# A change to a kernel

A Trainium2 kernel in raw Bass for eight cores. Each change is traced through the code before it is run; then its result is given, and at the end why.

## The inputs

From the reference program:

~~~python
kernel_name = 'mk_seq_preln_d1_jaxref_2048_41bc7e'
def setup_inputs(seed: int = 0):
    np.random.seed(seed)
    _w = jnp.asarray
    def _L0_attn_setup():
        import jax, jax.numpy as jnp
        import numpy as np
        B, S, DIM = (2, 2048, 2048)
        H, HD = (16, 128)
        WIN = 512
        ROPE_BASE = 10000.0
        INIT_STD = 0.02
        def _rope(x, cos, sin):
            x1 = x[..., 0::2]
            x2 = x[..., 1::2]
            c = cos[None, None]
            s = sin[None, None]
            r1 = x1 * c - x2 * s
            r2 = x1 * s + x2 * c
            return jnp.stack([r1, r2], axis=-1).reshape(x.shape)
        key = jax.random.key(seed)
        ks = jax.random.split(key, 5)
        x = jax.random.normal(ks[0], (B, S, DIM), dtype=jnp.float32)
        Wq = jax.random.normal(ks[1], (DIM, DIM), dtype=jnp.float32) * INIT_STD
        Wk = jax.random.normal(ks[2], (DIM, DIM), dtype=jnp.float32) * INIT_STD
        Wv = jax.random.normal(ks[3], (DIM, DIM), dtype=jnp.float32) * INIT_STD
        Wo = jax.random.normal(ks[4], (DIM, DIM), dtype=jnp.float32) * INIT_STD
        return {'x': x, 'Wq': Wq, 'Wk': Wk, 'Wv': Wv, 'Wo': Wo}
    _L0_attn_in = _L0_attn_setup()
    def _L0_ffn_setup():
        import jax, jax.numpy as jnp
        import numpy as np
        key = jax.random.key(seed)
        k1, k2, k3, k4, k5 = jax.random.split(key, 5)
        B, L, H, N = (2, 2048, 2048, 8192)
        x = jax.random.normal(k1, (B, L, H), dtype=jnp.float32)
        W0 = jax.random.normal(k2, (N, H), dtype=jnp.float32) * (1.0 / np.sqrt(H))
        bias0 = jax.random.normal(k3, (N,), dtype=jnp.float32) * 0.02
        W1 = jax.random.normal(k4, (H, N), dtype=jnp.float32) * (1.0 / np.sqrt(N))
        bias1 = jax.random.normal(k5, (H,), dtype=jnp.float32) * 0.02
        return {'x': x, 'W0': W0, 'bias0': bias0, 'W1': W1, 'bias1': bias1}
    _L0_ffn_in = _L0_ffn_setup()
    _d = {
        "L0_attn_x": _L0_attn_in["x"],
        "L0_attn_Wq": _L0_attn_in["Wq"],
        "L0_attn_Wk": _L0_attn_in["Wk"],
        "L0_attn_Wv": _L0_attn_in["Wv"],
        "L0_attn_Wo": _L0_attn_in["Wo"],
        "L0_ffn_W0": _L0_ffn_in["W0"],
        "L0_ffn_bias0": _L0_ffn_in["bias0"],
        "L0_ffn_W1": _L0_ffn_in["W1"],
        "L0_ffn_bias1": _L0_ffn_in["bias1"],
    }
    _x0 = _d["L0_attn_x"]
    _d["L0_attn_x"] = jax.random.normal(jax.random.fold_in(jax.random.key(seed), 1), (2, 8192, 2048), dtype=_x0.dtype)
    del _x0
    return _d
~~~

## The kernel

This version passes the check below. Parts that the changes do not touch are left out, as marked.

~~~python
import numpy as np
import ml_dtypes
from contextlib import ExitStack
import concourse.bass as bass
import concourse.mybir as mybir
from concourse.bass_utils import run_bass_kernel_spmd
F32 = mybir.dt.float32
BF16 = mybir.dt.bfloat16
AF = mybir.ActivationFunctionType
OP = mybir.AluOpType
BF = ml_dtypes.bfloat16
B, S, D, H, HD, WIN = 2, 8192, 2048, 16, 128, 512
TOWN = 2048
CTX = TOWN + WIN
DFF = 8192
SCALE = float(HD) ** -0.5
NEGM = -1.0e9
EPS = 1e-5
NU = 8
NT1 = CTX // 128
NT2 = TOWN // 128
NPROJ = 28 * NU
NITEM = NPROJ + 4 * NT2
NSTEP = 32 * NU
NGRP = NSTEP // 4
WR1 = 8
WR2 = 5
NKC, NVC, NQC = 6, 6, 4
KB = 1024
def proj_items():
    items = []
    for u in range(NU):
        for b in range(5):
            items += [("K", u, b, 0), ("K", u, b, 1), ("V", u, b, 0), ("V", u, b, 1)]
            if b:
                items += [("Q", u, b, 0), ("Q", u, b, 1)]
    for t in range(NT2):
        items += [("Y", t, fc, 0) for fc in range(4)]
    return items
ITEMS = proj_items()
ITEM_AT = {it: k for k, it in enumerate(ITEMS)}
LAST_OF_BLOCK = {(u, b): max(k for k, it in enumerate(ITEMS[:NPROJ]) if it[1:3] == (u, b))
                 for u in range(NU) for b in range(5)}
ROPES = [k for k, it in enumerate(ITEMS) if it[0] in "KQ"]
ROPE_NO = {k: r for r, k in enumerate(ROPES)}
VS = [k for k, it in enumerate(ITEMS) if it[0] == "V"]
V_NO = {k: r for r, k in enumerate(VS)}
DREL = [k for k, it in enumerate(ITEMS) if it[0] != "V"]
DREL_NO = {k: r for r, k in enumerate(DREL)}
def step_of(i):
    u, r = divmod(i, 32)
    qb, r = divmod(r, 8)
    hh, qc = divmod(r, 4)
    return u, qb, hh, qc
def last_step(u, qb):
    return (u * 4 + qb) * 8 + 7
def step_slot(i):
    u, r = divmod(i, 32)
    if u == 0:
        pos = 23 + r * 23 / 32
    elif u == 1:
        pos = 46 + r * 6 / 8
    else:
        pos = 28 * u + 14 + r * 7 / 8
    return int(4 * pos)
def ln_slot(t):
    b, j = divmod(t, 4)
    return (2, 6, 10, 13)[j] if b == 1 else 16 + 24 * (b - 2) + 6 * j + 1
def plan():
    at = {}
    for i in range(NSTEP):
        h = step_slot(i)
        assert h not in at
        at[h] = i
    for d in range(4):
        at[step_slot(NSTEP - 1) + 4 * (d + 1)] = NSTEP + d
    lns = {ln_slot(t): t for t in range(4, NT1)}
    lds = {ln_slot(t) + 2: t for t in range(4, NT1)}
    ev = [("X", t) for t in range(4)] + [("TB", 0), ("TB", 1), ("LS", 0)]
    for t in range(4):
        ev += [("LC", t), ("X", t + 4)]
        if t:
            ev.append(("LD", t - 1))
        ev += [("LS", t + 1), ("LT", t)]
    ev += [("LD", 3), ("LC", 4), ("X", 8), ("LS", 5)]
    blocks = {4 * LAST_OF_BLOCK[(u, b)] + 4: 5 * u + b for u in range(NU) for b in range(5)}
    turn = {}
    for h in range(4 * NITEM):
        k, q = divmod(h, 4)
        i = at.get(h)
        if q == 0 and k:
            ev.append(("RA", k - 1))
        if h in lds:
            ev.append(("LD", lds[h]))
        if i is not None:
            if i < NSTEP:
                ev.append(("S", i))
            if 1 <= i <= NSTEP:
                ev.append(("E", i - 1))
        if q == 0 and k >= 2 and ITEMS[k - 2][0] in "KQ":
            ev.append(("RD", k - 2))
        if q == 0 and k and ITEMS[k - 1][0] == "Y":
            ev.append(("RD", k - 1))
            if ITEMS[k - 1][2] == 3:
                ev.append(("LA", ITEMS[k - 1][1]))
        if i is not None:
            if i >= 7 and (i - 7) % 4 == 0:
                ev.append(("O", (i - 7) // 4))
            if 2 <= i <= NSTEP + 1:
                ev.append(("N", i - 2))
            if 3 <= i <= NSTEP + 2:
                turn[h + 1] = i - 3
        if h in lns:
            t = lns[h]
            ev.append(("LT", t))
            if t + 1 < NT1:
                ev.append(("LC", t + 1))
            if t + 2 < NT1:
                ev.append(("LS", t + 2))
            if t + 5 < NT1:
                ev.append(("X", t + 5))
            if t + 1 == NT1 - 1:
                ev.append(("MSK", 0))
        if h in blocks and blocks[h] + 2 < 5 * NU:
            ev.append(("TB", blocks[h] + 2))
        ev.append(("P", k, q))
        if h in turn:
            ev.append(("T", turn[h]))
        if ITEMS[k][0] == "Y" and q == 3:
            w = k - NPROJ
            if w % 4 == 1 and w >= 5:
                ev.append(("T2", (w - 5) // 4, 0))
            if w % 4 == 2 and w >= 6:
                ev.append(("T2", (w - 6) // 4, 1))
    ev += [("RD", NITEM - 1), ("LA", NT2 - 1), ("F1", 0, 0), ("T2", NT2 - 1, 0),
           ("F1", 0, 1), ("T2", NT2 - 1, 1)]
# ... lines 137 to 141 left out
PLAN = plan()
T_USE = {}
# ... lines 144 to 146 left out
def evicted(k):
    if ITEMS[k][0] == "V":
        return "sVev", V_NO[k] + 1
    return "sDrel", DREL_NO[k] + 1
def f2_order():
    order = [(t, n) for t in range(8) for n in range(8)]
    order += [(t, n) for n in range(8, 56) for t in range(8)]
    order += [(t, n) for t in range(8) for n in range(56, 64)]
    return order
F2_ORDER = f2_order()
def f2_piece_end(fc_no, q):
    if q >= 14:
        return "sF2", 8 * fc_no + 8
    return "sW1", 13 * fc_no + max(q, 1)
def ring2(j):
    half, r = divmod(j, 128)
    if r < 64:
        return half, "w0", r, 0
    return half, "w1", (r - 64) // 16, (r - 64) % 16
def ring2_end(j):
    half, kind, a, q = ring2(j)
    if kind == "w0":
        return "sF1", 64 * half + a + 1
    return f2_piece_end(4 * half + a, q)
def build_nc():
    nc = bass.Bass("TRN2", target_bir_lowering=False, dynamic_dma_scratch_size=16384)
    def dram_in(name, shape, dtype=F32):
        return nc.dram_tensor(name, shape, dtype, kind="ExternalInput").ap()
# ... lines 175 to 184 left out
    o_sp = nc.dram_tensor("o_sp", [4, 128, 8192], BF16, kind="Internal").ap()
    y_sp = nc.dram_tensor("y_sp", [TOWN, D], F32, kind="Internal").ap()
    l2_sp = nc.dram_tensor("l2_sp", [2, 128, 8, 2048], BF16, kind="Internal").ap()
    out = nc.dram_tensor("out", [TOWN, D], F32, kind="ExternalOutput").ap()
    base = (nc.sbuf_base + 63) // 64 * 64
    def sb(name, cols, dtype, kb):
        return nc.alloc_sbuf_tensor_at(name, [128, cols], dtype, offset=base + int(kb * KB))
    ln1T = [sb(f"ln1T{b}", 8192, BF16, 16 * b) for b in range(5)]
    wr = [sb(f"wr{j}", 2048, BF16, 80 + 4 * j) for j in range(WR1)]
    kc = [sb(f"kc{j}", 1024, BF16, 112 + 2 * j) for j in range(NKC)]
# ... lines 195 to 204 left out
    tt2 = [sb(f"tt2{j}", 512, BF16, 186 + j) for j in range(2)]
    xb = [sb("xb0", D, F32, 188), sb("xb1", D, F32, 196),
          sb("xb2", D, F32, 144), sb("xb3", D, F32, 152)]
    lnb = [sb(f"lnb{j}", D, BF16, 160 + 4 * j) for j in range(2)]
    wo = [sb(f"wo{j}", 8192, BF16, 16 * j) for j in range(4)]
    oT = [sb("oT0", 8192, BF16, 188), sb("oT1", 8192, BF16, 64)]
    yt = [sb(f"yt{j}", D, F32, 80 + 8 * j) for j in range(3)]
    l2s = [sb(f"l2s{j}", D, BF16, 104 + 4 * j) for j in range(2)]
    ln2b = [sb(f"ln2b{j}", D, BF16, 172 + 4 * j) for j in range(2)]
    wf = [sb(f"wf{j}", 2048, BF16, 112 + 4 * j) for j in range(WR2)]
    l2T = sb("l2T", 8 * 2048, BF16, 140)
    g = [sb(f"g{n}", 1024, BF16, 2 * n if n < 56 else 188 + 2 * (n - 56)) for n in range(64)]
    b1t = sb("b1t", D, F32, 132)
    yb = [sb(f"yb{j}", 512, F32, 172 + 2 * j) for j in range(8)]
    idm = sb("idm_s", 128, BF16, 204)
    bias0 = sb("bias0_s", 64, F32, 204.25)
    eps_t = sb("eps_t", 1, F32, 204.5)
    stats = sb("stats", 48, F32, 204.5625)
    aggr = sb("aggr", 8, F32, 204.8125)
    nmean = sb("nmean", 4, F32, 204.875)
    rstdl = sb("rstdl", 4, F32, 204.9375)
    rstd = sb("rstd", 4, F32, 205)
    nmr = sb("nmr", 4, F32, 205.0625)
    mneg = sb("mneg", 8, F32, 205.125)
    sums = sb("sums", 8, F32, 205.1875)
    rec = sb("rec", 8, F32, 205.25)
    ctx = ExitStack()
    with ctx:
        e = ctx.enter_context
        psA = e(nc.psum_tensor("psA", [128, 1024], F32))
        psB = e(nc.psum_tensor("psB", [128, 1024], F32))
        psS = e(nc.psum_tensor("psS", [128, 1024], F32))
        psTO = e(nc.psum_tensor("psTO", [128, 1024], F32))
        wide = [psA, psB, psS, psTO]
        psS16 = psS.bitcast(BF16)
        psT16 = psTO.bitcast(BF16)
        def bank(n):
            return wide[n // 2][:, (n % 2) * 512:(n % 2) * 512 + 512]
        names = (["sIdm", "sB0", "sMsk", "sSt", "sAl", "sLn", "sLT", "sLda", "sLdb",
                  "sP", "sVev", "sDrel", "sE2", "sRp", "sKQ", "sS", "sMka", "sTtr", "sE", "sRec",
                  "sNrm", "sT", "sTc", "sO", "sOe", "sYa", "sYs", "sLa2", "sF1", "sGel",
                  "sF2", "sW1", "sFe", "sB1", "sBd", "sL2ld"]
                 + [f"sX{j}" for j in range(4)] + [f"sTab{j}" for j in range(2)]
                 + [f"sWr{j}" for j in range(WR1)] + [f"sWf{j}" for j in range(WR2)]
                 + [f"sWo{j}" for j in range(4)] + [f"sOst{j}" for j in range(2)]
                 + [f"sOT{j}" for j in range(2)] + [f"sXy{j}" for j in range(3)]
                 + [f"sYst{j}" for j in range(3)] + [f"sL2s{j}" for j in range(2)]
                 + [f"sYb{j}" for j in range(8)] + [f"sOut{j}" for j in range(8)])
        sem = {n: e(nc.semaphore(n)) for n in names}
        def chunk_end(u, b):
            return last_step(u, min(b, 3))
        with nc.Block() as blk:
            @blk.gpsimd
            def _(p):
                for j in range(6 * NU):
                    u, r = divmod(j, 6)
                    if 1 <= j <= 7:
                        p.wait_ge(sem["sSt"], (2, 3, 3, 5, 6, 14, 14)[j - 1])
                    if j >= WR1:
                        uo, ro = divmod(j - WR1, 6)
                        kind = ("K", "K", "V", "V", "Q", "Q")[ro]
                        which = (0, 1, 1, 1, 0, 1)[ro]
                        p.wait_ge(sem["sP"], ITEM_AT[(kind, uo, 4, which)] + 1)
                    p.dma_start(wr[j % WR1][:], wqkv[j, :, :]).then_inc(sem[f"sWr{j % WR1}"], 16)
                for fc in range(4):
                    p.wait_ge(sem["sP"], LAST_OF_BLOCK[(NU - 1, fc)] + 1)
                    for q in range(4):
                        p.dma_start(wo[fc][:, q * 2048:(q + 1) * 2048],
                                    wo_r[4 * fc + q, :, :]).then_inc(sem[f"sWo{fc}"], 16)
                p.wait_ge(sem["sO"], NGRP)
                for j in range(256):
                    half, kind, a, q = ring2(j)
                    if j >= WR2:
                        name, value = ring2_end(j - WR2)
                        p.wait_ge(sem[name], value)
                    src = w0_r[a, :, :] if kind == "w0" else w1_r[16 * a + q, :, :]
                    p.dma_start(wf[j % WR2][:], src).then_inc(sem[f"sWf{j % WR2}"], 16)
            @blk.sync
            def _(s):
                s.dma_start(idm[:], idm_in).then_inc(sem["sIdm"], 16)
                yload = [0]
                def ost_done(grp):
                    for j in range(2):
                        n = (grp - j) // 2 + 1
                        if n > 0:
                            s.wait_ge(sem[f"sOst{j}"], 16 * n)
                def load_yb(ei):
                    half, r = divmod(ei, 32)
                    fc, t = divmod(r, 8)
                    if ei >= 8:
                        s.wait_ge(sem[f"sOut{t}"], 16 * (ei // 8))
                    row = (half * 8 + t) * 128
                    s.dma_start(yb[t][:], y_sp[row:row + 128, fc * 512:(fc + 1) * 512]
                                ).then_inc(sem[f"sYb{t}"], 16)
                for ev in PLAN:
                    if ev[0] == "X":
                        t = ev[1]
                        if t >= 4:
                            s.wait_ge(sem["sLn"], t - 3)
                        s.dma_start(xb[t % 4][:], x_ctx[t * 128:(t + 1) * 128, :]
                                    ).then_inc(sem[f"sX{t % 4}"], 16)
                    elif ev[0] == "TB":
                        n = ev[1]
                        if n >= 2:
# ... lines 309 to 313 left out
                    elif ev[0] == "MSK":
                        s.wait_ge(sem["sLn"], NT1 - 1)
                        s.dma_start(msk[:], msk_in).then_inc(sem["sMsk"], 16)
                        s.dma_start(bias0[:], bias0_t).then_inc(sem["sB0"], 16)
                    elif ev[0] == "O":
                        gi = ev[1]
# ... lines 320 to 374 left out
                        s.wait_ge(sem["sTc"], T_USE[("T2", t, 1)] + 1)
                        s.dma_start(l2_sp[t // 8, :, t % 8, :], l2s[t % 2][:]
                                    ).then_inc(sem[f"sL2s{t % 2}"], 16)
                    elif ev[0] == "F1":
                        if ev[1:] == (0, 60):
                            s.wait_ge(sem["sTc"], len(T_USE))
                            for j in range(3):
                                s.wait_ge(sem[f"sYst{j}"], 16 * ((NT2 - 1 - j) // 3 + 1))
                            for ei in range(8):
                                load_yb(ei)
                    elif ev[0] == "F2":
                        half, fc = ev[1:]
                        if half == 0 and fc == 0:
                            s.wait_ge(sem["sL2s0"], 16 * 8)
                            s.wait_ge(sem["sL2s1"], 16 * 8)
                            s.wait_ge(sem["sF1"], 64)
                            s.dma_start(l2T[:].rearrange("p (t f) -> p t f", t=8), l2_sp[1, :, :, :]
                                        ).then_inc(sem["sL2ld"], 16)
                        for t in range(8):
                            ei = 32 * half + 8 * fc + t
                            row = (half * 8 + t) * 128
                            s.wait_ge(sem["sFe"], ei + 1)
                            s.dma_start(out[row:row + 128, fc * 512:(fc + 1) * 512],
                                        yb[t][:]).then_inc(sem[f"sOut{t}"], 16)
                        if 4 * half + fc < 7:
                            for t in range(8):
                                load_yb(32 * half + 8 * fc + 8 + t)
                for t in range(8):
                    s.wait_ge(sem[f"sOut{t}"], 16 * 8)
            @blk.tensor
            def _(tn):
                tn.wait_ge(sem["sIdm"], 16)
                for ev in PLAN:
                    if ev[0] == "LT":
                        t = ev[1]
                        tn.wait_ge(sem["sLn"], t + 1)
                        if t >= 2:
                            tn.wait_ge(sem["sLda"], t - 1)
                            tn.wait_ge(sem["sLdb"], t - 1)
                        pt = (psS16, psT16)[t % 2]
                        for ic in range(16):
                            ins = tn.transpose(pt[:, ic * 128:(ic + 1) * 128],
                                               lnb[t % 2][:, ic * 128:(ic + 1) * 128], idm[:])
                        ins.then_inc(sem["sLT"], 1)
                    elif ev[0] == "P":
                        k, q = ev[1:]
                        kind, u, b, x = ITEMS[k]
                        pb = bank(k % 4)
                        if q == 0:
                            if k >= 4:
                                name, value = evicted(k - 4)
                                tn.wait_ge(sem[name], value)
                            if kind in "KVQ":
                                if u == 0 and kind == "K" and x == 0:
                                    tn.wait_ge(sem["sLda"], 4 * (b + 1))
                                    tn.wait_ge(sem["sLdb"], 4 * (b + 1))
                                if (kind == "K" and b == 0) or (kind == "Q" and b == 1):
                                    j = 6 * u + x + (4 if kind == "Q" else 0)
                                    tn.wait_ge(sem[f"sWr{j % WR1}"], 16 * (j // WR1 + 1))
                                if kind == "V" and b == 0 and x == 0:
                                    for j in (6 * u + 2, 6 * u + 3):
                                        tn.wait_ge(sem[f"sWr{j % WR1}"], 16 * (j // WR1 + 1))
                            else:
                                if u == 0:
                                    tn.wait_ge(sem[f"sWo{b}"], 64)
                                if u % 4 == 0 and b == 0:
                                    tn.wait_ge(sem[f"sOT{(u // 4) % 2}"], 16 * (u // 8 + 1))
                        if kind in "KQ":
                            w = wr[(6 * u + x + (4 if kind == "Q" else 0)) % WR1]
                            for i in range(4 * q, 4 * q + 4):
                                ins = tn.matmul(pb, w[:, i * 128:(i + 1) * 128],
                                                ln1T[b][:, i * 512:(i + 1) * 512],
                                                start=(i == 0), stop=(i == 15))
                        elif kind == "V":
                            half, i0 = q // 2, q % 2 * 8
                            tt = 2 * x + half
                            pv = pb[:, half * 256:half * 256 + 256]
                            w = wr[(6 * u + 2 + i0 // 8) % WR1]
                            for i in range(i0, i0 + 8):
                                ins = tn.matmul(pv, ln1T[b][:, i * 512 + tt * 128:
                                                            i * 512 + (tt + 1) * 128],
                                                w[:, (i % 8) * 256:(i % 8 + 1) * 256],
                                                start=(i == 0), stop=(i == 15))
                        else:
                            ob = oT[(u // 4) % 2]
                            for h in range(4 * q, 4 * q + 4):
                                ins = tn.matmul(pb, ob[:, h * 512 + (u % 4) * 128:
                                                       h * 512 + (u % 4 + 1) * 128],
                                                wo[b][:, h * 512:(h + 1) * 512],
                                                start=(h == 0), stop=(h == 15))
                        if q == 3:
                            ins.then_inc(sem["sP"], 1)
                    elif ev[0] == "S":
                        i = ev[1]
                        u, qb, hh, qc = step_of(i)
                        if hh == 0 and qc == 0:
                            lastk = ITEM_AT[("Q", u, qb + 1, 1)]
                            tn.wait_ge(sem["sKQ"], ROPE_NO[lastk] + 1)
                        if i:
                            tn.wait_ge(sem["sTtr"], i)
                        else:
                            tn.wait_ge(sem["sLda"], NT1)
                            tn.wait_ge(sem["sLdb"], NT1)
                        qt = qc_[(4 * u + qb) % NQC][:, hh * 512 + qc * 128:hh * 512 + (qc + 1) * 128]
                        k0 = kc[(5 * u + qb) % NKC]
                        k1 = kc[(5 * u + qb + 1) % NKC]
                        n0 = 512 - qc * 128
                        cuts = sorted({0, n0, 512, 640})
                        for lo, hi in zip(cuts[:-1], cuts[1:]):
                            kt, c0 = (k0, hh * 512 + qc * 128) if lo < n0 else (k1, hh * 512 - n0)
                            ins = tn.matmul(psS[:, lo:hi], qt, kt[:, c0 + lo:c0 + hi],
                                            start=True, stop=True)
                        ins.then_inc(sem["sS"], 1)
                    elif ev[0] == "T":
                        i = ev[1]
                        n = T_USE[ev]
                        tn.wait_ge(sem["sNrm"], i + 1)
                        if n:
                            tn.wait_ge(sem["sTc"], n)
                        for j in range(5):
                            ins = tn.transpose(psT16[:, j * 128:(j + 1) * 128],
                                               pex[i % 4][:, j * 128:(j + 1) * 128], idm[:])
                        ins.then_inc(sem["sT"], 1)
                    elif ev[0] == "O":
                        gi = ev[1]
                        u, qb, hh, _q = step_of(4 * gi)
                        tn.wait_ge(sem["sTc"], T_USE[("T", 4 * gi + 3)] + 1)
                        tn.wait_ge(sem["sVev"], V_NO[ITEM_AT[("V", u, qb + 1, 1)]] + 1)
                        if gi:
                            tn.wait_ge(sem["sOe"], gi)
                        for n, jc in enumerate((3, 4, 0, 1, 2, 5, 6, 7)):
                            lo, hi = max(0, jc - 4), min(3, jc)
                            vt = vc[(5 * u + qb + jc // 4) % NVC][
                                :, (jc % 4) * 256 + hh * 128:(jc % 4) * 256 + (hh + 1) * 128]
                            off = lo * 640 + (jc - lo) * 128
                            cnt = hi - lo + 1
                            if cnt == 1:
                                src = pT[gi % 2][:, off:off + 128]
                            else:
                                src = pT[gi % 2][:, off:off + cnt * 512].rearrange(
                                    "p (q c) -> p q c", c=512)[:, :, 0:128]
# ... lines 516 to 529 left out
                    elif ev[0] == "F1":
# ... lines 531 to 540 left out
                        elif half == 1 and n < 2:
                            tn.wait_ge(sem["sFe"], 24 + 2 * n + 2)
                        else:
                            tn.wait_ge(sem["sGel"], 64 * half + n - 1)
                        lv = l2T[:].rearrange("p (t i c) -> p t i c", t=8, i=16)
# ... lines 546 to 549 left out
                                                lv[:, 4 * c:4 * c + 4, i, :],
                                                start=(i == 0), stop=(i == 15))
                        ins.then_inc(sem["sF1"], 1)
                    elif ev[0] == "F2":
                        half, fc = ev[1:]
                        fn = 4 * half + fc
                        j0 = 128 * half + 64 + 16 * fc
                        asked = set()
                        for t, n in F2_ORDER:
                            j = j0 + n // 4
                            if j not in asked:
                                asked.add(j)
                                tn.wait_ge(sem[f"sWf{j % WR2}"], 16 * (j // WR2 + 1))
                            if n == 0:
                                if fc:
                                    tn.wait_ge(sem["sFe"], 8 * fn - 8 + t + 1)
                                elif half == 0 and t >= 4:
                                    tn.wait_ge(sem["sGel"], 63 + (t - 4) // 2)
                                elif half == 1 and t >= 4:
                                    tn.wait_ge(sem["sGel"], 127 + (t - 4) // 2)
                                elif half == 1:
                                    tn.wait_ge(sem["sFe"], 28 + t + 1)
                            if fc == 0:
                                if t == 0 and 0 < n < 56:
                                    tn.wait_ge(sem["sGel"], 64 * half + n + 1)
                                elif t == 0:
                                    tn.wait_ge(sem["sGel"], 64 * half + n + 1)
                            bk = (t + 4) % 8 if half == 0 else t
                            ins = tn.matmul(bank(bk), g[n][:, t * 128:(t + 1) * 128],
                                            wf[j % WR2][:, (n % 4) * 512:(n % 4 + 1) * 512],
                                            start=(n == 0), stop=(n == 63))
                            if n == 63:
                                ins.then_inc(sem["sF2"], 1)
                            elif t == 7 and n % 4 == 3 and 7 <= n < 56:
                                ins.then_inc(sem["sW1"], 1)
            @blk.scalar
            def _(sc):
                al = [0]
                def rstd_chain(t, done, src, dst, free):
                    j = t % 4
                    sc.wait_ge(sem[done[0]], done[1])
                    sc.activation(rstdl[:, j:j + 1], aggr[:, 2 * j + 1:2 * j + 2], AF.Ln,
                                  bias=eps_t[:]).then_inc(sem["sAl"], 1)
                    al[0] += 1
                    sc.wait_ge(sem["sAl"], al[0])
                    sc.activation(rstd[:, j:j + 1], rstdl[:, j:j + 1], AF.Exp,
                                  scale=-0.5).then_inc(sem["sAl"], 1)
                    al[0] += 1
                    sc.wait_ge(sem["sAl"], al[0])
                    sc.activation(nmr[:, j:j + 1], nmean[:, j:j + 1], AF.Identity,
                                  scale=rstd[:, j:j + 1]).then_inc(sem["sAl"], 1)
                    al[0] += 1
                    sc.wait_ge(sem["sAl"], al[0])
                    if free is not None:
                        sc.wait_ge(sem[free[0]], free[1])
                    return sc.activation(dst[:], src[:], AF.Identity, scale=rstd[:, j:j + 1],
                                         bias=nmr[:, j:j + 1])
                for ev in PLAN:
                    if ev[0] == "LC":
                        t = ev[1]
                        ins = rstd_chain(t, ("sSt", t + 1), xb[t % 4], lnb[t % 2],
                                         ("sLT", t - 1) if t >= 2 else None)
                        ins.then_inc(sem["sLn"], 1)
                    elif ev[0] == "LD":
                        t = ev[1]
                        sc.wait_ge(sem["sLT"], t + 1)
                        dst = ln1T[t // 4][:].rearrange("p (i s) -> p i s", i=16)[
                            :, 8:16, (t % 4) * 128:(t % 4 + 1) * 128]
                        pt = (psS16, psT16)[t % 2]
                        sc.copy(dst, pt[:, 1024:2048].rearrange("p (i s) -> p i s", i=8)
                                ).then_inc(sem["sLdb"], 1)
                    elif ev[0] == "RA":
                        k = ev[1]
                        kind, u, b, x = ITEMS[k]
                        pb = bank(k % 4)
                        if kind == "Y":
                            continue
                        sc.wait_ge(sem["sP"], k + 1)
                        if kind in "KQ":
                            r = ROPE_NO[k]
                            if r >= 2:
                                sc.wait_ge(sem["sRp"], r - 1)
                            pr = wide[(k % 4) // 2]
                            c0 = (k % 2) * 512
                            sc.copy(e2[r % 2][0:64, :], pr[64:128, c0:c0 + 512])
                            sc.copy(e2[r % 2][64:128, :], pr[0:64, c0:c0 + 512]
                                    ).then_inc(sem["sE2"], 1)
                        else:
                            c = 5 * u + b
                            if c >= NVC:
                                uo, bo = divmod(c - NVC, 5)
                                sc.wait_ge(sem["sO"], chunk_end(uo, bo) // 4 + 1)
                            sc.copy(vc[c % NVC][:, x * 512:(x + 1) * 512], pb
                                    ).then_inc(sem["sVev"], 1)
                    elif ev[0] == "E":
                        i = ev[1]
                        sc.wait_ge(sem["sTtr"], i + 1)
                        if i >= 4:
                            sc.wait_ge(sem["sT"], T_USE[("T", i - 4)] + 1)
                        sc.activation(pex[i % 4][:], sneg[i % 2][:], AF.Exp,
                                      bias=mneg[:, i % 8:i % 8 + 1], scale=-1.0,
                                      accum_out=sums[:, i % 8:i % 8 + 1]
                                      ).then_inc(sem["sE"], 1)
                    elif ev[0] == "T":
                        i = ev[1]
                        gi, qc = divmod(i, 4)
                        if gi >= 2 and qc == 0:
                            sc.wait_ge(sem["sO"], gi - 1)
                        sc.wait_ge(sem["sT"], T_USE[ev] + 1)
                        sc.copy(pT[gi % 2][:, qc * 640:(qc + 1) * 640], psT16[:, 0:640]
                                ).then_inc(sem["sTc"], 1)
                    elif ev[0] == "O":
                        gi = ev[1]
                        sc.wait_ge(sem["sO"], gi + 1)
                        if gi >= 2:
                            sc.wait_ge(sem[f"sOst{gi % 2}"], 16 * (gi // 2))
                        sc.copy(ost[gi % 2][:], psTO[:, 512:1024]).then_inc(sem["sOe"], 1)
                    elif ev[0] == "LA":
                        t = ev[1]
                        free = ("sT", T_USE[("T2", t - 2, 1)] + 1) if t >= 2 else None
                        ins = rstd_chain(t, ("sYs", t + 1), yt[t % 3], ln2b[t % 2], free)
                        ins.then_inc(sem["sLa2"], 1)
                    elif ev[0] == "F1":
                        half, n = ev[1:]
                        if half == 0 and n == 0:
                            sc.wait_ge(sem["sB0"], 16)
                        if half == 0 and n == 40:
                            for j in range(3):
                                sc.wait_ge(sem[f"sYst{j}"], 16 * ((NT2 - 1 - j) // 3 + 1))
                            for j in range(2):
                                sc.wait_ge(sem[f"sL2s{j}"], 16 * 8)
                        sc.wait_ge(sem["sF1"], 64 * half + n + 1)
                        sc.activation(g[n][:], wide[2 * half + n % 2][:], AF.Gelu,
                                      bias=bias0[:, n:n + 1]).then_inc(sem["sGel"], 1)
            @blk.vector
            def _(v):
                v.memset(eps_t[:], EPS)
                nst = [0]
                for ev in PLAN:
                    if ev[0] == "LS":
                        t = ev[1]
                        j = t % 4
                        v.wait_ge(sem[f"sX{j}"], 16 * (t // 4 + 1))
                        so = (t % 2) * 24
                        for q in range(4):
                            ins = v.bn_stats(stats[:, so + 6 * q:so + 6 * q + 6],
                                             xb[j][:, q * 512:(q + 1) * 512])
                        ins.then_inc(sem["sRec"], 1)
                        nst[0] += 1
                        v.wait_ge(sem["sRec"], nst[0])
                        v.bn_aggr(aggr[:, 2 * j:2 * j + 2], stats[:, so:so + 24]
                                  ).then_inc(sem["sRec"], 1)
                        nst[0] += 1
                        v.wait_ge(sem["sRec"], nst[0])
                        v.tensor_scalar(nmean[:, j:j + 1], aggr[:, 2 * j:2 * j + 1], -1.0, None,
                                        OP.mult).then_inc(sem["sSt"], 1)
                    elif ev[0] == "LD":
                        t = ev[1]
                        v.wait_ge(sem["sLT"], t + 1)
                        dst = ln1T[t // 4][:].rearrange("p (i s) -> p i s", i=16)[
                            :, 0:8, (t % 4) * 128:(t % 4 + 1) * 128]
                        pt = (psS16, psT16)[t % 2]
                        v.tensor_copy(dst, pt[:, 0:1024].rearrange("p (i s) -> p i s", i=8)
                                      ).then_inc(sem["sLda"], 1)
                    elif ev[0] == "RD":
                        k = ev[1]
                        kind, u, b, x = ITEMS[k]
                        pb = bank(k % 4)
                        if kind in "KQ":
                            r = ROPE_NO[k]
                            n = 5 * u + b
                            v.wait_ge(sem[f"sTab{n % 2}"], 16 * (n // 2 + 1))
                            v.wait_ge(sem["sE2"], r + 1)
                            v.tensor_tensor(tt1[r % 2][:], pb, tab[n % 2][:, 0:512], OP.mult
                                            ).then_inc(sem["sDrel"], 1)
                            v.tensor_tensor(tt2[r % 2][:], e2[r % 2][:], tab[n % 2][:, 512:1024],
                                            OP.mult).then_inc(sem["sRp"], 1)
                            if kind == "K":
                                if n >= NKC:
                                    uo, bo = divmod(n - NKC, 5)
                                    v.wait_ge(sem["sS"], chunk_end(uo, bo) + 1)
                                dst = kc[n % NKC]
                            else:
                                cq = 4 * u + b - 1
                                if cq >= NQC:
                                    uo, bo = divmod(cq - NQC, 4)
                                    v.wait_ge(sem["sS"], last_step(uo, bo) + 1)
                                dst = qc_[cq % NQC]
                            v.wait_ge(sem["sRp"], r + 1)
                            v.tensor_tensor(dst[:, x * 512:(x + 1) * 512], tt1[r % 2][:],
                                            tt2[r % 2][:], OP.add).then_inc(sem["sKQ"], 1)
                        elif kind == "Y":
                            t, fc = u, b
                            j = t % 3
                            if fc == 0:
                                v.wait_ge(sem[f"sXy{j}"], 16 * (t // 3 + 1))
                            v.wait_ge(sem["sP"], k + 1)
                            yc = yt[j][:, fc * 512:(fc + 1) * 512]
                            v.tensor_tensor(yc, pb, yc, OP.add).then_inc(sem["sDrel"], 1)
                            v.wait_ge(sem["sDrel"], DREL_NO[k] + 1)
                            so = (t % 2) * 24
                            v.bn_stats(stats[:, so + 6 * fc:so + 6 * fc + 6], yc
                                       ).then_inc(sem["sYa"], 1)
# ... lines 753 to 763 left out
                    elif ev[0] == "S":
                        i = ev[1]
                        u, qb, hh, qc = step_of(i)
                        if i == 0:
                            v.wait_ge(sem["sMsk"], 16)
                            v.wait_ge(sem["sLn"], NT1)
                        if i >= 2:
                            v.wait_ge(sem["sE"], i - 1)
                        v.wait_ge(sem["sS"], i + 1)
                        if qb == 0:
                            slab = 640 * (qc + 1)
                            sc_, mk_ = psS[:, 0:640], msk[:, slab:slab + 640]
                        else:
                            sc_ = psS[:].rearrange("p (h c) -> p h c", h=2)[:, :, 0:128]
                            mk_ = msk[:, 0:1024].rearrange("p (h c) -> p h c", h=2)[:, :, 0:128]
# ... lines 779 to 799 left out
                    elif ev[0] == "F2":
# ... lines 801 to 808 left out
                        for t in range(8):
                            bk = (t + 4) % 8 if half == 0 else t
                            v.wait_ge(sem["sBd"], e0 + t + 1)
                            v.wait_ge(sem["sF2"], e0 + t + 1)
# ... lines 813 to 815 left out
def _host_prep(inputs):
# ... lines 817 to 828 left out
    def by_head(w):
        return w.T[:, perm].reshape(16, 128, H, HD).transpose(2, 1, 0, 3).reshape(NU, 2, 128, 2048)
# ... lines 831 to 845 left out
    def per_core_inputs(core):
# ... lines 847 to 849 left out
        if q == 0:
            xc = np.concatenate([np.zeros((WIN, D), np.float32), x[b, 0:TOWN]], axis=0)
        else:
            xc = x[b, r0: r0 + TOWN + WIN]
        xc = np.ascontiguousarray(xc)
# ... lines 855 to 865 left out
        for qc in range(4):
            m = std.copy()
            if q == 0:
                kpos = qc * 128 + np.arange(640)[None, :]
                m = np.where(kpos >= WIN, m, NEGM).astype(np.float32)
            slabs.append(m)
        msk = np.concatenate(slabs, axis=1).astype(BF)
        return dict(x_ctx=xc, wqkv=wqkv, wo_r=wo_r, w0_r=w0_r, w1_r=w1_r, bias0_t=bias0_t,
                    bias1_b=bias1_b, tab=tab, msk=np.ascontiguousarray(msk), idm=idm)
    return [per_core_inputs(c) for c in range(8)]
def kernel(**inputs):
    in_maps = _host_prep(inputs)
    nc = build_nc()
    res = run_bass_kernel_spmd(nc, in_maps, core_ids=list(range(8)))
    x = np.asarray(inputs["L0_attn_x"])
    full = np.empty((B, S, D), dtype=np.float32)
    for c in range(8):
        b, q = c // 4, c % 4
        full[b, q * TOWN:(q + 1) * TOWN, :] = res.results[c]["out"]
    return full
~~~

## The check

Each version is built for the chip and then run in the instruction-level simulator with its race detector on. The run must end, and the outputs must be finite and agree with the reference within bounds. A version can fail by a data race, a semaphore race, a deadlock, NaN or inf, wrong values, a read of memory that it has not written, or a refusal by the build. The simulator fills memory that was never written with NaN and refuses most reads of bytes that still belong to an earlier tile.

## Change 1, to the kernel above

~~~diff
--- before.py
+++ after.py
@@ -76,13 +76,11 @@
         at[step_slot(NSTEP - 1) + 4 * (d + 1)] = NSTEP + d
     lns = {ln_slot(t): t for t in range(4, NT1)}
     lds = {ln_slot(t) + 2: t for t in range(4, NT1)}
-    ev = [("X", t) for t in range(4)] + [("TB", 0), ("TB", 1), ("LS", 0)]
-    for t in range(4):
-        ev += [("LC", t), ("X", t + 4)]
-        if t:
-            ev.append(("LD", t - 1))
-        ev += [("LS", t + 1), ("LT", t)]
-    ev += [("LD", 3), ("LC", 4), ("X", 8), ("LS", 5)]
+    ev = [("X", t) for t in range(4)]
+    ev += [("LS", 0), ("LC", 0), ("X", 4), ("TB", 0), ("LS", 1), ("LT", 0), ("LC", 1), ("X", 5),
+           ("LS", 2), ("LT", 1), ("LD", 0), ("LC", 2), ("X", 6), ("LS", 3), ("LT", 2), ("LD", 1),
+           ("LC", 3), ("X", 7), ("LT", 3), ("LD", 2), ("LD", 3),
+           ("LS", 4), ("LC", 4), ("X", 8), ("TB", 1), ("LS", 5)]
     blocks = {4 * LAST_OF_BLOCK[(u, b)] + 4: 5 * u + b for u in range(NU) for b in range(5)}
     turn = {}
     for h in range(4 * NITEM):
@@ -240,7 +238,7 @@
         psT16 = psTO.bitcast(BF16)
         def bank(n):
             return wide[n // 2][:, (n % 2) * 512:(n % 2) * 512 + 512]
-        names = (["sIdm", "sB0", "sMsk", "sSt", "sAl", "sLn", "sLT", "sLda", "sLdb",
+        names = (["sIdm", "sEps", "sB0", "sMsk", "sSt", "sAl", "sLn", "sLT", "sLda", "sLdb",
                   "sP", "sVev", "sDrel", "sE2", "sRp", "sKQ", "sS", "sMka", "sTtr", "sE", "sRec",
                   "sNrm", "sT", "sTc", "sO", "sOe", "sYa", "sYs", "sLa2", "sF1", "sGel",
                   "sF2", "sW1", "sFe", "sB1", "sBd", "sL2ld"]
@@ -410,7 +408,8 @@
                         tn.wait_ge(sem["sLn"], t + 1)
                         if t >= 2:
                             tn.wait_ge(sem["sLda"], t - 1)
-                            tn.wait_ge(sem["sLdb"], t - 1)
+                        if t >= 4:
+                            tn.wait_ge(sem["sLdb"], t - 3)
                         pt = (psS16, psT16)[t % 2]
                         for ic in range(16):
                             ins = tn.transpose(pt[:, ic * 128:(ic + 1) * 128],
@@ -427,7 +426,7 @@
                             if kind in "KVQ":
                                 if u == 0 and kind == "K" and x == 0:
                                     tn.wait_ge(sem["sLda"], 4 * (b + 1))
-                                    tn.wait_ge(sem["sLdb"], 4 * (b + 1))
+                                    tn.wait_ge(sem["sLdb"], 4 * b + 2)
                                 if (kind == "K" and b == 0) or (kind == "Q" and b == 1):
                                     j = 6 * u + x + (4 if kind == "Q" else 0)
                                     tn.wait_ge(sem[f"sWr{j % WR1}"], 16 * (j // WR1 + 1))
@@ -474,7 +473,7 @@
                             tn.wait_ge(sem["sTtr"], i)
                         else:
                             tn.wait_ge(sem["sLda"], NT1)
-                            tn.wait_ge(sem["sLdb"], NT1)
+                            tn.wait_ge(sem["sLdb"], NT1 - 2)
                         qt = qc_[(4 * u + qb) % NQC][:, hh * 512 + qc * 128:hh * 512 + (qc + 1) * 128]
                         k0 = kc[(5 * u + qb) % NKC]
                         k1 = kc[(5 * u + qb + 1) % NKC]
@@ -585,6 +584,8 @@
             @blk.scalar
             def _(sc):
                 al = [0]
+                sc.wait_ge(sem["sEps"], 1)
+                sc.activation(rstdl[:, 3:4], eps_t[:], AF.Ln, bias=eps_t[:])
                 def rstd_chain(t, done, src, dst, free):
                     j = t % 4
                     sc.wait_ge(sem[done[0]], done[1])
@@ -616,8 +617,9 @@
                         dst = ln1T[t // 4][:].rearrange("p (i s) -> p i s", i=16)[
                             :, 8:16, (t % 4) * 128:(t % 4 + 1) * 128]
                         pt = (psS16, psT16)[t % 2]
-                        sc.copy(dst, pt[:, 1024:2048].rearrange("p (i s) -> p i s", i=8)
-                                ).then_inc(sem["sLdb"], 1)
+                        if t >= 2:
+                            sc.copy(dst, pt[:, 1024:2048].rearrange("p (i s) -> p i s", i=8)
+                                    ).then_inc(sem["sLdb"], 1)
                     elif ev[0] == "RA":
                         k = ev[1]
                         kind, u, b, x = ITEMS[k]
@@ -683,7 +685,7 @@
                                       bias=bias0[:, n:n + 1]).then_inc(sem["sGel"], 1)
             @blk.vector
             def _(v):
-                v.memset(eps_t[:], EPS)
+                v.memset(eps_t[:], EPS).then_inc(sem["sEps"], 1)
                 nst = [0]
                 for ev in PLAN:
                     if ev[0] == "LS":
@@ -705,11 +707,12 @@
                                         OP.mult).then_inc(sem["sSt"], 1)
                     elif ev[0] == "LD":
                         t = ev[1]
+                        ni = 16 if t < 2 else 8
                         v.wait_ge(sem["sLT"], t + 1)
                         dst = ln1T[t // 4][:].rearrange("p (i s) -> p i s", i=16)[
-                            :, 0:8, (t % 4) * 128:(t % 4 + 1) * 128]
+                            :, 0:ni, (t % 4) * 128:(t % 4 + 1) * 128]
                         pt = (psS16, psT16)[t % 2]
-                        v.tensor_copy(dst, pt[:, 0:1024].rearrange("p (i s) -> p i s", i=8)
+                        v.tensor_copy(dst, pt[:, 0:ni * 128].rearrange("p (i s) -> p i s", i=ni)
                                       ).then_inc(sem["sLda"], 1)
                     elif ev[0] == "RD":
                         k = ev[1]
~~~

### Trace

1. Hunks in order.
 - `plan()`: new prologue list over `X`, `TB`, `LS`, `LC`, `LT`, `LD`.
 - Names: adds `sEps`.
 - Tensor `LT`: the `sLdb` wait becomes `t >= 4`, value `t - 3`.
 - Tensor `P`: the `sLdb` wait becomes `4 * b + 2`.
 - Tensor `S`: `sLdb` becomes `NT1 - 2`.
 - Scalar start: a wait on `sEps`, then a `Ln` into `rstdl[:, 3:4]`.
 - Scalar `LD`: copies only for `t >= 2`.
 - Vector start: the memset increments `sEps`.
 - Vector `LD`: `ni` is 16 for `t < 2`, else 8, over `ln1T` and psS/psTO.

2. Event completeness of the prologue. Old loop: X0..X8, TB0, TB1, LS0..LS5, LC0..LC4, LT0..LT3, LD0..LD3. New list: X0..3 then X4..8; LS0,1,2,3,4,5; LC0..4; LT0..3; LD0..3; TB0 and TB1. Every event appears once and each kind stays in ascending order, so the counting semaphores `sSt`, `sLn`, `sLT`, `sLda` keep their meaning. The main loop continues with h=2: LT4, LC5, LS6, X9, and h=4: LD4.

3. Can the new order stop? Each queue is written out.
 - Sync: X0-3, X4 (sLn>=1), TB0, X5 (sLn>=2), X6 (3), X7 (4), X8 (5), TB1.
 - Vector: LS0, LS1, LS2, LD0, LS3, LD1, LD2, LD3, LS4, LS5.
 - Scalar: LC0, LC1, LC2, LC3, LD2, LD3, LC4 as work.
 - Tensor: LT0, LT1, LT2, LT3.
 LC0 needs sSt 1. LT0 needs sLn 1. LC1 needs sSt 2. LT1 needs sLn 2. LD0 on vector needs sLT 1. LC2 needs sSt 3 and sLT 1. LT2 needs sLn 3 and sLda 1. LS3 needs only X3. LD1 needs sLT 2. LC3 needs sSt 4 and sLT 2. LT3 needs sLn 4 and sLda 2. LD2 and LD3 need sLT 3 and 4. LS4 needs sX0 at 32, from X4, which needs LC0. LC4 needs sSt 5 and sLT 3. X8 needs sLn 5. LS5 needs X5. Every wait points at something reachable, so no cycle forms.

4. The scalar's skipped `LD` for t=0 and 1 still executes `sc.wait_ge(sem["sLT"], t + 1)`. LD0 follows LT1 in the plan and needs only LT0; LD1 needs LT1, whose inputs are LC1 and `lnb[1]`, earlier on the scalar queue. Neither holds up LC2 or LC3 wrongly.

5. The gpsimd side waits for sSt 2, 3, 3, 5, 6, 14, 14. Weight j=1 is needed by item 1 and arrives after LS1; j=2 and 3 after LS2; j=4 after LS4; j=5 after LS5. Later LS events come from `lns`: h=2, 6, 10, 13 give LS6 to LS9, then 16+24(b-2)+6j+1 gives LS10 at h=17 onward. sSt 14 is LS13, at h=35. Weights 6 and 7 belong to u=1, so nothing earlier depends on them.

6. Does the reduced `sLdb` count still protect PSUM? The scalar increments are now LD2=1, LD3=2, LD4=3, up to LD19=18. LT2 overwrites psS after LT0; its only reader is now vector LD0, and `sLda >= 1` covers it. LT3 overwrites psTO with `sLda >= 2`. LT4 requires `sLda >= 3` (vector LD2) and `sLdb >= 1` (scalar LD2). LT11 requires sLdb 8, which is LD9. LT19 requires 16, which is LD17. The values match exactly at the first, a middle and the last trip.

7. Projection reads: for block b the tiles are 4b..4b+3, and the scalar share ends at LD(4b+3), count 4b+2. b=0 gives 2 (LD2, LD3), b=2 gives 10 (LD11), b=4 gives 18 (LD19). For b=0, tiles 0 and 1 have rows 8..15 from the vector copy, covered by `sLda >= 4`. In `S`, `NT1 - 2` = 18 is the last value reached. A larger printed wait would hang, but the printed code has no other `sLdb` wait; left-out lines cannot be checked.

8. The widened vector copy: `pt[:, 0:2048]` in bf16 is 4096 bytes, two banks, viewed as 16 by 128; the destination is `[:, 0:16, ...]` of a 16 by 512 view, with equal shapes. The skill "Advanced Engine Details and Errata" says trn2 allows one instruction to read several PSUM banks. A bf16 read is legal at element alignment. Does another engine share those banks meanwhile? During LD0 on psS, tensor may run LT1 on psTO, while LT2 is held by sLda. During LD1 on psTO, tensor may run LT2 on psS and LT3 is held. Scalar LD2 reads bank 5 and vector LD2 bank 4. The banks stay apart.

9. Statistics slots: LS4 rewrites `aggr[:, 0:2]` and `nmean[:, 0:1]`, read by LC0. LS4 waits for sX0 32; X4 was issued after sLn 1, so LC0 has finished. LS5 follows X5 after LC1 likewise. `stats` halves are reused by t-2, whose `bn_aggr` completion was waited through `sRec`. `lnb[t%2]` reuse keeps the wait on sLT t-1.

10. The warm-up activation reads `eps_t` as input and bias. Its writer, the memset, increments sEps on completion, and the scalar waits for 1. The value is ln(2e-5), finite. It writes `rstdl[:, 3:4]` with no increment; is LC3's write of the same column ordered after it? Chain LC0 issues another `Ln`, then waits `sAl >= 1`. "PSUM — Partial Sum Buffer" states that the ScalarE queue is strict FIFO, and that activation's completion stands behind the warm-up. Many more sAl waits pass before LC3. The column's reader in LC3 waits for sAl from LC3's own `Ln`. No stale value can be read.

11. `sEps` has one increment and one wait, and about 90 names stay below 256. An SBUF `[P,1]` fp32 operand is legal for `Ln`, as in the existing chain.

12. Table loads: TB0 and TB1 now go out later. `RD` waits `sTab{n % 2}` at 16 for n=0 and 1, so lateness is covered. TB2 comes at the end of block 0, after TB1 on the same queue. The `tab` placement and part of the `TB` branch are left out; moving the write later collides only with a buffer live in the prologue, while the old order already had both tables resident throughout it.

13. Weighing: waits, counts and shapes all match the redistributed copies. The riskiest new access is the vector's full two-bank read in LD0/LD1 against LT2/LT3, closed by `tn.wait_ge(sem["sLda"], t - 1)`; next is the unsignalled `rstdl` write, closed by the first sAl wait. The remaining uncertainty lies in unseen lines. The forecast is a pass.

Verdict before the run: it passes the check (chance of passing: 93 in 100).

### Result

The version passed the check. It also gave the right result on a Trainium2 chip.

## Why change 1 passed

A near version failed with a semaphore race:

~~~text
SemaphoreRace: PE (I-1525) waits for semaphore $109 sLdb >= 2, which can be met by DVE (I-23641) (incremented it to 2) and also by Activation (I-20684) (incremented it to 3): on hardware the wait may pass after either.
~~~

From that version to this one:

~~~diff
--- before.py
+++ after.py
@@ -409,5 +409,6 @@
                         if t >= 2:
                             tn.wait_ge(sem["sLda"], t - 1)
-                            tn.wait_ge(sem["sLdb"], t - 1)
+                        if t >= 4:
+                            tn.wait_ge(sem["sLdb"], t - 3)
                         pt = (psS16, psT16)[t % 2]
                         for ic in range(16):
@@ -426,5 +427,5 @@
                                 if u == 0 and kind == "K" and x == 0:
                                     tn.wait_ge(sem["sLda"], 4 * (b + 1))
-                                    tn.wait_ge(sem["sLdb"], 4 * (b + 1))
+                                    tn.wait_ge(sem["sLdb"], 4 * b + 2)
                                 if (kind == "K" and b == 0) or (kind == "Q" and b == 1):
                                     j = 6 * u + x + (4 if kind == "Q" else 0)
@@ -473,5 +474,5 @@
                         else:
                             tn.wait_ge(sem["sLda"], NT1)
-                            tn.wait_ge(sem["sLdb"], NT1)
+                            tn.wait_ge(sem["sLdb"], NT1 - 2)
                         qt = qc_[(4 * u + qb) % NQC][:, hh * 512 + qc * 128:hh * 512 + (qc + 1) * 128]
                         k0 = kc[(5 * u + qb) % NKC]
@@ -707,15 +708,11 @@
                     elif ev[0] == "LD":
                         t = ev[1]
+                        ni = 16 if t < 2 else 8
                         v.wait_ge(sem["sLT"], t + 1)
                         dst = ln1T[t // 4][:].rearrange("p (i s) -> p i s", i=16)[
-                            :, 0:8, (t % 4) * 128:(t % 4 + 1) * 128]
+                            :, 0:ni, (t % 4) * 128:(t % 4 + 1) * 128]
                         pt = (psS16, psT16)[t % 2]
-                        v.tensor_copy(dst, pt[:, 0:1024].rearrange("p (i s) -> p i s", i=8)
+                        v.tensor_copy(dst, pt[:, 0:ni * 128].rearrange("p (i s) -> p i s", i=ni)
                                       ).then_inc(sem["sLda"], 1)
-                        if t < 2:
-                            dst = ln1T[0][:].rearrange("p (i s) -> p i s", i=16)[
-                                :, 8:16, t * 128:(t + 1) * 128]
-                            v.tensor_copy(dst, pt[:, 1024:2048].rearrange("p (i s) -> p i s", i=8)
-                                          ).then_inc(sem["sLdb"], 1)
                     elif ev[0] == "RD":
                         k = ev[1]
~~~

The riskiest place is the reuse of `psT16` and `psS16` by LT2 and LT3. They overwrite a tile that LD0 or LD1 must have read in full. For `t < 2` the vector copy now takes all 16 groups (`ni = 16 if t < 2 else 8`) and increments only `sLda`, so `tn.wait_ge(sem["sLda"], t - 1)` covers the whole tile. `sLdb` then has a single incrementing engine, Activation, with counts 1 to 18 for LD2 to LD19. The waits follow: `t - 3`, `4 * b + 2` and `NT1 - 2`.

The near version split the vector copy, and its second half incremented `sLdb`. LT3 waited for `sLdb` >= 2. The message names DVE's increment to 2, which by count is LD1's, and Activation's increment to 3, LD2's. Activation's LD2 waits for LT2 and stands behind LC3, which needs LS3, and LS3 comes before LD1 on the vector queue. Of the copy counts, LT2 needs only LD0's. So LD0 plus LD2 could also make 2, while `sLda` >= 2 proves only LD1's first half. LT3 could then overwrite `pt[:, 1024:2048]` before it was read; that order was not run. The deciding rule, that an increment which a wait does not count must be ordered after the wait or after the increments that it counts, is the one that the message applies. The lines show that the order is really open.

The trace in hindsight. Step 6 decided it: it named vector LD0 as the only reader of the tile that LT2 overwrites, gave `sLda` as the cover, and matched the Activation counts at LT4, LT11 and LT19. The recount agrees: LD9 is 8, LD17 is 16, LD19 is 18. Step 10 goes from strict FIFO to completion order, which is an inference; the simulator and chip runs showed no fault there. Step 12 rested partly on left-out lines, the `TB` branch and the placement of `tab`, and the pass settles that doubt for this version. The trace never asked whether two engines could increment `sLdb`, though its counts imply one.

To carry over. When copy work moves from one engine to another, check for each wait on a counting semaphore that every increment it does not count is still ordered after the wait or after the increments it counts, and recount every such wait.
